# A change to a kernel

A Trainium2 kernel in Tile for eight cores. Each change is traced through the code before it is run; then its result is given, and at the end why.

## The inputs

From the reference program:

~~~python
kernel_name = 'mk_prb_d1_jaxref_r4_d07222'
~~~

The reference program's inputs, by name, type and shape, before any split over the cores:

~~~text
L0_attn_h_t: bfloat16 [8, 1024, 256]
L0_attn_W_DQ: bfloat16 [256, 32]
L0_attn_b_DQ: bfloat16 [32]
L0_attn_W_UQ: bfloat16 [32, 1024]
L0_attn_b_UQ: bfloat16 [1024]
L0_attn_W_DKV: bfloat16 [256, 32]
L0_attn_b_DKV: bfloat16 [32]
L0_attn_W_UK: bfloat16 [32, 1024]
L0_attn_b_UK: bfloat16 [1024]
L0_attn_W_UV: bfloat16 [32, 1024]
L0_attn_b_UV: bfloat16 [1024]
L0_attn_W_QR: bfloat16 [32, 256]
L0_attn_b_QR: bfloat16 [256]
L0_attn_W_KR: bfloat16 [256, 32]
L0_attn_b_KR: bfloat16 [32]
L0_attn_W_O: bfloat16 [1024, 256]
L0_attn_b_O: bfloat16 [256]
L0_ffn_g_info: bfloat16 [12, 2, 256]
L0_ffn_W_qkv: bfloat16 [256, 768]
L0_ffn_W_proj: bfloat16 [256, 256]
L0_ffn_b_proj: bfloat16 [256]
~~~

## The kernel

This version passes the check below. Parts that the changes do not touch are left out, as marked.

~~~python
import math
import concourse.bass as bass
import concourse.tile as tile
from concourse import mybir
from concourse.masks import make_identity
F32 = mybir.dt.float32
F16 = mybir.dt.float16
BF16 = mybir.dt.bfloat16
I32 = mybir.dt.int32
AF = mybir.ActivationFunctionType
ALU = mybir.AluOpType
AX = mybir.AxisListType
NT = 8
NH = 8
FH = 16
SCALE = 1.0 / math.sqrt(160.0)
EPS = 1e-5
EB = 20
SHIFT = 20.0
SLOT = 904.0
def input_shard_spec():
    return {"L0_attn_h_t": (("core_a", "core_b", "hbm"), None, None)}
def kernel(tc, ins, outs):
# ... lines 24 to 28 left out
    with contextlib.ExitStack() as st:
        cp = st.enter_context(tc.sbuf_pool(name="const", bufs=1))
        wp = st.enter_context(tc.sbuf_pool(name="work", bufs=2))
        ep = st.enter_context(tc.sbuf_pool(name="ep", bufs=1))
        ps_s = st.enter_context(tc.psum_pool(name="ps_s", bufs=2))
        ps_m = st.enter_context(tc.psum_pool(name="ps_m", bufs=2))
        ps_a = st.enter_context(tc.psum_pool(name="ps_a", bufs=2))
# ... lines 36 to 43 stand in the diff
        xv = I("h_t")[0].rearrange("(p n) d -> p n d", n=NT)
        nc.sync.dma_start(out=x_sb[:, 0:2, :], in_=xv[:, 0:2, :])
        nc.scalar.dma_start(out=x_sb[:, 2:4, :], in_=xv[:, 2:4, :])
        nc.sync.dma_start(out=x_sb[:, 4:6, :], in_=xv[:, 4:6, :])
# ... lines 48 to 54 left out
        wt0 = ep.tile([128, 2, 1024], BF16, tag="E", bufs=EB, name="wt0")
        wt1 = ep.tile([128, 2, 1024], BF16, tag="E", bufs=EB, name="wt1")
# ... lines 57 to 68 left out
        nc.sync.dma_start(out=qg[:], in_=J("g_info")[0, 0:1, :].broadcast_to([128, 256]))
# ... lines 70 to 76 left out
        wo = ep.tile([128, NH, 256], BF16, tag="E", bufs=EB, name="wo")
# ... lines 78 to 117 left out
        nc.vector.reciprocal(out=rstd[:], in_=std[:])
        nc.vector.scalar_tensor_tensor(out=nmr[:], in0=mv[:, :, 0], scalar=-1.0, in1=rstd[:], op0=ALU.mult, op1=ALU.mult)
        for n in (0, 1, 2, 3, 4, 5, 6, 7):
            eng = nc.vector if n in (0, 1, 2, 6) else nc.gpsimd
# ... lines 122 to 131 left out
        uvT = cp.tile([128, NH, 34], BF16, name="uvT")
        aw = cp.tile([33, NH, 64], F16, name="aw")
        nw = cp.tile([128, 2, 256], F16, name="nw")
        biasb = cp.tile([128, 256], F16, name="biasb")
        def f_wT(src, dst, r):
            p = psa([128, NH, 34], BF16)
            for h in range(NH):
                nc.tensor.transpose(out=p[:, h, 0:r], in_=src[0:r, h * 128:(h + 1) * 128], identity=idb[0:r, 0:r])
            nc.scalar.copy(out=dst[:, :, 0:r], in_=p[:, :, 0:r])
        def f_aw():
            p = psm([33, NH, 32])
            for h in range(NH):
                nc.tensor.matmul(out=p[:, h, :], lhsT=uqT[:, h, 0:33], rhs=ukT[:, h, 0:32], start=True, stop=True)
            nc.vector.tensor_scalar(out=aw[:, :, 0:32], in0=p[:], scalar1=SCALE, scalar2=None, op0=ALU.mult)
            nc.gpsimd.tensor_scalar(out=aw[:, :, 32:64], in0=wqr[0:33, 0:256].rearrange("p (h d) -> p h d", d=32),
                                    scalar1=SCALE, scalar2=0.0, op0=ALU.mult, op1=ALU.add)
        def f_nw(c):
            p = psm([128, 256])
            for j in range(4):
                h = 4 * c + j
                nc.tensor.matmul(out=p[32 * j:32 * j + 32, :], lhsT=uvT[:, h, 0:32], rhs=wo[:, h, :],
                                 start=True, stop=True)
            nc.vector.tensor_copy(out=nw[:, c, :], in_=p[:])
        def f_biasb():
            p = psm([128, 256])
            for h in range(NH):
                nc.tensor.matmul(out=p[:], lhsT=uvT[:, h, 32:33].broadcast_to([128, 128]), rhs=wo[:, h, :], start=(h == 0),
# ... lines 159 to 161 left out
            nc.vector.tensor_copy(out=biasb[:], in_=p[:])
        def tr_quarter(u):
            pt = psm([128, 2, 256], F16)
# ... lines 165 to 168 left out
            nc.vector.tensor_copy(out=xnT[:, :, u * 256:(u + 1) * 256], in_=pt[:])
        qT = cp.tile([128, 4, 1024], F16, name="qT")
        kE = cp.tile([128, 4, 1024], F16, name="kE")
        kO = cp.tile([128, 4, 1024], F16, name="kO")
# ... lines 173 to 179 stand in the diff
            if qk == 0:
                nc.vector.tensor_scalar(out=q_[:, sl], in0=p[:, 0:w], scalar1=c1[:], scalar2=None, op0=ALU.add)
            else:
                if pm:
                    kt = wp.tile([128, 256], F16, tag="kt", name="kt")
                    nc.vector.tensor_copy(out=kt[:], in_=p[:, 0:w])
                    for i, o in enumerate((e_, o_)):
                        nc.gpsimd.tensor_scalar(out=o[:, sl], in0=kt[:], scalar1=mEO[:, i:i + 1],
                                                scalar2=cEO[:, i:i + 1], op0=ALU.mult, op1=ALU.add)
                    return
                nc.vector.tensor_scalar(out=e_[:, sl], in0=p[:, 0:w], scalar1=mEO[:, 0:1], scalar2=cEO[:, 0:1],
                                        op0=ALU.mult, op1=ALU.add)
# ... lines 192 to 194 left out
                else:
                    nc.vector.tensor_scalar(out=o_[:, sl], in0=p[:, 0:w], scalar1=mEO[:, 1:2], scalar2=cEO[:, 1:2],
                                            op0=ALU.mult, op1=ALU.add)
        stage = {}
        def f_up(qk, u):
            if not stage:
                stage[0] = ep.tile([128, 2, 1024], F16, tag="E", bufs=EB, name="stage")
            p = psm([128, 256])
            for k in range(2):
                nc.tensor.matmul(out=p[:], lhsT=wqkv[:, k, qk * 256 + 128:qk * 256 + 256], rhs=xnT[:, k, u * 256:u * 256 + 256],
                                 start=(k == 0), stop=(k == 1))
            nc.vector.tensor_copy(out=stage[0][:, qk, u * 256:u * 256 + 256], in_=p[:])
        def f_fill(i):
            g = 2 + i % 2
            t, a = ((kE, cEO[:, 0:1]), (kO, cEO[:, 1:2]), (qT, c1[:]))[i // 2]
            nc.gpsimd.tensor_scalar(out=t[:, g, :], in0=wqp[:, 0].rearrange("p k h d -> p (k h d)"), scalar1=0.0, scalar2=a, op0=ALU.mult, op1=ALU.add)
        def f_sc(qk):
            for h in range(8):
                t = qT if qk == 0 else kO if h % 2 else kE
                j = 32 * (h % 4)
                nc.sync.dma_start(out=t[j:j + 16, 2 + h // 4, :], in_=stage[0][16 * h:16 * h + 16, qk, :])
# ... lines 216 to 229 left out
        E = {}
        S = {}
        def s_half(m):
# ... lines 233 to 238 left out
            sc = S[m % 2]
            if seq[m][0] == "f":
# ... lines 241 to 248 left out
                nc.scalar.activation(out=et[:, m % 2, :], in_=sc[:], func=AF.Exp, scale=0.25)
            else:
                _, q0, nq, hp, k0, nk = seq[m]
                v = sc[:].rearrange("p (j b q) -> p j b q", j=2, b=nk)
                kk, ko = (kd, 512) if chain else (k2, 0)
                if not chain:
                    for j in range(2):
                        rs = slice(64 * j, 64 * j + 64)
                        nc.tensor.matmul(out=v[:, j, :, :], lhsT=oneK[rs, :],
                                         rhs=mq[rs, hp, None, q0 % 512:q0 % 512 + nq].broadcast_to([64, nk, nq]),
                                         start=True, stop=False, skip_group_check=True)
                for i in range(nk):
                    ks = slice((k0 + i) * 128 - ko, (k0 + i + 1) * 128 - ko)
                    for j in range(2):
                        rs = slice(64 * j, 64 * j + 64)
                        nc.tensor.matmul(out=v[:, j, i, :], lhsT=kk[rs, ks], rhs=q2[rs, hp, q0:q0 + nq],
                                         start=False, stop=True, skip_group_check=True)
                nc.scalar.activation(out=et[:, m % 2, :], in_=sc[:], func=AF.Exp)
        accs = {}
        zall = cp.tile([128, 16, 4, 2, 2], F32, name="zall")
        def av_ffn(m):
# ... lines 270 to 272 left out
            last = kp == 3 and eo == 1
            if first:
                accs["a"] = [psa([128, 512]) for _ in range(2)]
            acc = [a[:, 0:272].rearrange("p (h q s d) -> p h q s d", h=4, q=2, s=2) for a in accs["a"]]
            for b in range(2):
                kb = 2 * kp + b
                for j in range(2):
                    hd = 2 * j + eo
                    for qb in range(2):
                        for r in range(2):
                            rs = slice(64 * r, 64 * r + 64)
                            nc.tensor.matmul(out=acc[r][:, hd, qb, :, :], lhsT=et[rs, j, b, qb * 128:(qb + 1) * 128],
                                             rhs=va[rs, kb, 4 * g + hd, :, :],
                                             start=(first and b == 0 and j == 0 and qb == 0),
                                             stop=(last and b == 1 and j == 1 and qb == 1), skip_group_check=True)
# ... lines 288 to 302 stand in the diff
                                        in1=selq[:, None, 2 * c:2 * c + 2, :].broadcast_to([128, 4, 2, 2]), op=ALU.mult)
                o1 = wp.tile([128, 4, 2, 2, 16], F32, tag="o1", name="o1")
                nc.gpsimd.tensor_tensor(out=o1[:], in0=fs[:, :, :, :, 0:16],
                                        in1=zr[:, :, :, :, None].broadcast_to([128, 4, 2, 2, 16]), op=ALU.mult)
# ... lines 307 to 313 stand in the diff
            nb = nq // 128
            et = E[m // 2][:, m % 2, :].rearrange("p (j b q) -> p j b q", j=2, b=nk)
            first = hp % 2 == 0 and k0 == 0
            last = hp % 2 == 1 and k0 + nk == NT
            if hp == 0 and k0 == 0:
                uns[q0] = wp.tile([128, 2, 256], F16, tag="un", bufs=5, name="un")
            if first:
                accs["a"] = [psa([128, 512]) for _ in range(2)]
            w = 136 * nb
            acc = [a[:, 0:w].rearrange("p (h q d) -> p h q d", h=4, q=nb) for a in accs["a"]]
            for b in range(nk):
                for j in range(2):
                    for qb in range(nb):
                        for r in range(2):
                            rs = slice(64 * r, 64 * r + 64)
                            nc.tensor.matmul(out=acc[r][:, 2 * (hp % 2) + j, qb, :], lhsT=et[rs, j, b, qb * 128:(qb + 1) * 128],
                                             rhs=vm[rs, k0 + b, :], start=(first and b == 0 and j == 0 and qb == 0),
                                             stop=(last and b == nk - 1 and j == 1 and qb == nb - 1), skip_group_check=True)
            if m % 2 == 1:
                E.pop(m // 2)
# ... lines 334 to 351 stand in the diff
            nc.vector.tensor_scalar(out=y[:].bitcast(I32), in0=x[:].bitcast(I32), scalar1=1, scalar2=None,
                                    op0=ALU.logical_shift_right)
            nc.vector.tensor_scalar(out=y[:].bitcast(I32), in0=y[:].bitcast(I32), scalar1=-1, scalar2=0x5F3759DF,
                                    op0=ALU.mult, op1=ALU.add)
            for _ in range(2):
                eng.tensor_tensor(out=t[:], in0=y[:], in1=y[:], op=ALU.mult)
                eng.tensor_tensor(out=t[:], in0=t[:], in1=x[:], op=ALU.mult)
                eng.tensor_scalar(out=t[:], in0=t[:], scalar1=-0.5, scalar2=1.5, op0=ALU.mult, op1=ALU.add)
                eng.tensor_tensor(out=y[:], in0=y[:], in1=t[:], op=ALU.mult)
            return y
        wg = cp.tile([128, 2, 48], F16, name="wg")
        ss = cp.tile([128, NT, FH], F32, name="ss")
        vraw = cp.tile([128, NT, 256], F16, name="vraw")
        bkvr16 = cp.tile([1, 48], F16, name="bkvr16")
        sims = cp.tile([128, 3, NT], F32, name="sims")
        vm = cp.tile([128, NT, 34], F16, name="vm")
        mall = cp.tile([128, 8, 2], F32, name="mall")
        selk = cp.tile([128, NT, 2], F32, name="selk")
        selq = cp.tile([128, NT, 2], F32, name="selq")
        unsel = cp.tile([128, NT, 2], F32, name="unsel")
        va = cp.tile([128, NT, FH, 2, 17], BF16, name="va")
        of = cp.tile([128, NT, 256], F16, name="of")
# ... lines 374 to 376 left out
        def f_wg0():
            qgf = wp.tile([128, 256], F32, tag="qgf", bufs=1, name="qgf")
            nc.gpsimd.tensor_tensor(out=qgf[:], in0=qg[:], in1=qg[:], op=ALU.mult)
            tmps.append(qgf)
            for k in range(2):
                tmp = wp.tile([128, 256], F32, tag="wgt", name="wgt")
                nc.gpsimd.tensor_tensor(out=tmp[:], in0=wqkv[:, k, 0:256], in1=qg[:], op=ALU.mult)
                tmps.append(tmp)
        def f_wg1():
            qss = wp.tile([128, FH], F32, tag="qss", bufs=1, name="qss")
            nc.vector.tensor_reduce(out=qss[:], in_=tmps[0][:].rearrange("p (h d) -> p h d", d=16), axis=AX.X, op=ALU.add)
            tmps.append(rsqrt(qss, [128, FH], "qg", nc.gpsimd))
# ... lines 389 to 417 left out
        def f_v(n):
            p = psm([128, 256])
            for k in range(2):
                nc.tensor.matmul(out=p[:], lhsT=xnT[:, k, n * 128:(n + 1) * 128], rhs=wqkv[:, k, 512:768],
                                 start=(k == 0), stop=(k == 1))
            nc.vector.tensor_copy(out=vraw[:, n, :], in_=p[:])
# ... lines 424 to 447 left out
        def f_mask1():
            pt = psm([2, 128])
            nc.tensor.transpose(out=pt[:], in_=mg[:], identity=id32[:])
            m2 = cp.tile([2, 1], F32, name="m2")
            nc.vector.tensor_reduce(out=m2[:], in_=pt[:], axis=AX.X, op=ALU.max)
            nc.vector.tensor_scalar(out=m22[:], in0=id32[0:2, 0:2], scalar1=m2[:], scalar2=None, op0=ALU.mult)
        def f_mask2():
# ... lines 455 to 467 left out
            for n in range(NT):
                nc.gpsimd.tensor_copy(out=va[:, n, :, :, 16], in_=selk[:, n, None, :].broadcast_to([128, FH, 2]))
                for s in range(2):
                    eng = nc.vector if (s == 0 and (n < 2 or n % 2 == 0)) or (s == 1 and n < 1) else nc.gpsimd
                    eng.tensor_scalar(out=va[:, n, :, s, 0:16],
                                      in0=vraw[:, n, :].rearrange("p (h d) -> p h d", d=16),
                                      scalar1=selk[:, n, s:s + 1], scalar2=0.0, op0=ALU.mult, op1=ALU.add)
# ... lines 475 to 490 left out
        def f_k(u):
            sl = slice(u * 256, (u + 1) * 256)
            p = psm([128, 256])
# ... lines 494 to 496 left out
            if u >= 2:
                so = slice((u - 2) * 256, (u - 1) * 256)
                nc.vector.scalar_tensor_tensor(out=kd[:, so], in0=p[:], scalar=bkv[:], in1=k2[:, so], op0=ALU.add,
                                               op1=ALU.subtract)
        def f_c(u):
            sl = slice(u * 256, (u + 1) * 256)
            p = psm([32, 256])
# ... lines 504 to 506 left out
        def f_q(hp, c):
            sl = slice(c * 256, (c + 1) * 256)
            p = psm([128, 256])
            nc.tensor.matmul(out=p[:], lhsT=aw[:, 2 * hp:2 * hp + 2, :], rhs=cq[:, sl], start=True, stop=True)
            nc.vector.tensor_copy(out=q2[:, hp, sl], in_=p[:])
        nmT = cp.tile([NH, 512], F16, name="nmT")
# ... lines 513 to 524 stand in the diff
                nc.vector.tensor_reduce(out=nm2[:, 2 * hp + j, t:t + 1], in_=ps[j][:], axis=AX.X, op=ALU.max, negate=True)
        nms = {}
        def f_nm(qb):
            nms[qb] = wp.tile([128, NH], F16, tag="nm", name="nm")
            with nc.allow_low_precision(reason="softmax shift rounded to fp16"):
                nc.vector.tensor_reduce(out=nms[qb][:], in_=nmq[qb][:], axis=AX.X, op=ALU.min)
        def f_maxT(qb):
            pt = psm([NH, 128], F16)
            nc.tensor.transpose(out=pt[:], in_=nms[qb][:], identity=id16[:])
            nc.vector.tensor_copy(out=nmT[:, qb % 4 * 128:qb % 4 * 128 + 128], in_=pt[:])
        def f_maxD(c):
            dl = slice(c % 2 * 256, c % 2 * 256 + 256)
            for hp in range(4):
                for j in range(2):
                    nc.sync.dma_start(out=mq[64 * j:64 * j + 1, hp, dl], in_=nmT[2 * hp + j:2 * hp + j + 1, dl])
        flag = cp.tile([1, 1], I32, name="flag")
        gd = {}
        def f_guard1():
            g1 = ep.tile([128, 4, 256], F32, tag="E", bufs=EB, name="g1")
            a, b = g1[:, 0, :], g1[:, 1, :]
            for c in range(4):
                nc.vector.tensor_tensor(
                    out=a.rearrange("p (g c h n s) -> p c g h n s", g=4, c=4, h=4, n=2)[:, c],
                    in0=zall[:].rearrange("p (g c) h n s -> p c g h n s", g=4)[:, c],
                    in1=unsel[:, None, None, 2 * c:2 * c + 2, :].broadcast_to([128, 4, 4, 2, 2]), op=ALU.add)
            nc.vector.tensor_scalar(out=a, in0=a, scalar1=1e-25, scalar2=None, op0=ALU.is_ge)
            nc.vector.tensor_scalar(out=b, in0=zall[:].rearrange("p u h n s -> p (u h n s)"), scalar1=1e30,
                                    scalar2=None, op0=ALU.is_le)
            nc.vector.tensor_tensor(out=a, in0=a, in1=b, op=ALU.mult)
# ... lines 554 to 556 left out
        def f_guard2():
            pt = psm([1, 128])
            nc.tensor.transpose(out=pt[:], in_=gd["ok"][:], identity=id32[:])
            mn = cp.tile([1, 1], F32, name="mn")
            nc.vector.tensor_reduce(out=mn[:], in_=pt[:], axis=AX.X, op=ALU.min)
            nc.vector.tensor_scalar(out=flag[:], in0=mn[:], scalar1=0.5, scalar2=None, op0=ALU.is_lt)
        def f_guard3():
# ... lines 564 to 570 stand in the diff
                w = wp.tile([128, 128], F32, tag="fbw", bufs=1, name="fbw")
                sc = wp.tile([128, 4], F32, tag="fsc", bufs=1, name="fsc")
                o0 = wp.tile([128, 16], F32, tag="fo0", bufs=1, name="fo0")
                for s in range(2):
                    for n in range(NT):
                        nc.vector.tensor_copy(out=w[:], in_=selk[:, n, s:s + 1].broadcast_to([128, 128]))
                        nc.tensor.matmul(out=pA[:, 0:128], lhsT=w[:], rhs=id32[:], start=True, stop=True)
                        nc.vector.tensor_scalar(out=mb[:, s, n * 128:(n + 1) * 128], in0=pA[:, 0:128], scalar1=-1.0,
                                                scalar2=1e30, op0=ALU.add, op1=ALU.mult)
                for g in range(4):
                    for j in range(4):
                        rs = slice(64 * (j // 2), 64 * (j // 2) + 64)
                        kk = kO if j % 2 else kE
                        h = 4 * g + j
                        for n in range(NT):
                            for s in range(2):
                                for t, p in enumerate((pA, pB)):
                                    ts = slice(t * 512, (t + 1) * 512)
                                    nc.tensor.matmul(out=p[:], lhsT=qT[rs, g, n * 128:(n + 1) * 128], rhs=kk[rs, g, ts],
                                                     start=True, stop=True)
                                    nc.vector.tensor_tensor(out=sm[:, ts], in0=p[:], in1=mb[:, s, ts], op=ALU.add)
                                nc.vector.tensor_reduce(out=sc[:, 0:1], in_=sm[:], axis=AX.X, op=ALU.max)
                                nc.vector.tensor_scalar(out=sc[:, 1:2], in0=sc[:, 0:1], scalar1=-0.25, scalar2=None,
                                                        op0=ALU.mult)
                                nc.scalar.activation(out=ee[:, 0, :], in_=sm[:], func=AF.Exp, scale=0.25,
                                                     bias=sc[:, 1:2], accum_out=sc[:, 2:3])
                                pt = pA[:].bitcast(F16)
                                for k in range(NT):
# ... lines 599 to 601 left out
                                for k in range(NT):
                                    nc.tensor.matmul(out=pB[:, 0:16], lhsT=ee[:, 1, k * 128:(k + 1) * 128],
                                                     rhs=vraw[:, k, 16 * h:16 * h + 16], start=(k == 0), stop=(k == NT - 1))
                                nc.vector.reciprocal(out=sc[:, 3:4], in_=sc[:, 2:3])
                                nc.vector.tensor_tensor(out=sc[:, 3:4], in0=sc[:, 3:4], in1=selq[:, n, s:s + 1], op=ALU.mult)
                                if s == 0:
                                    nc.vector.tensor_scalar(out=o0[:], in0=pB[:, 0:16], scalar1=sc[:, 3:4], scalar2=None,
                                                            op0=ALU.mult)
                                else:
                                    nc.vector.scalar_tensor_tensor(out=of[:, n, 16 * h:16 * h + 16], in0=pB[:, 0:16],
# ... lines 612 to 621 left out
        def f_unT(q0, qb, k):
            pt = psm([128, 128], F16)
            nc.tensor.transpose(out=pt[:], in_=uns[q0][:, qb, k * 128:(k + 1) * 128], identity=id16[:])
            uts[q0 // 128 + qb, k] = wp.tile([128, 128], F16, tag="ut", bufs=6, name="ut")
            nc.vector.tensor_copy(out=uts[q0 // 128 + qb, k][:], in_=pt[:])
# ... lines 627 to 634 left out
        def f_xb(i):
            parts[i] = ep.tile([128, 4, 256], F32, tag="E", bufs=EB, name="part")
            nc.gpsimd.tensor_tensor(out=parts[i][:], in0=x_sb[:, 4 * i:4 * i + 4, :],
                                    in1=biasb[:, None, :].broadcast_to([128, 4, 256]), op=ALU.add)
        def f_part(n):
            p = psm([128, 256])
            (mm_mla if n < 4 else mm_ffn)(p, n)
            nc.vector.tensor_tensor(out=parts[n // 4][:, n % 4, :], in0=p[:], in1=parts[n // 4][:, n % 4, :], op=ALU.add)
        def f_out(n):
            p = psm([128, 256])
            (mm_ffn if n < 4 else mm_mla)(p, n)
            res = wp.tile([128, 256], BF16, tag="res", bufs=3, name="res")
            nc.vector.tensor_tensor(out=res[:], in0=p[:], in1=parts[n // 4][:, n % 4, :], op=ALU.add)
            rv = ep.tile([128, 8, 256], BF16, tag="E", bufs=EB, name="rv")
# ... lines 649 to 652 left out
            nc.sync.dma_start(out=out.rearrange("r (p n) d -> p r n d", n=NT)[:, :, n, :], in_=rv[:])
        class Job:
            def __init__(self, slot, dl, pe, banks, dve, f, mode=128, tol=120, key=None, after=(), gap=1, pool=0):
                self.slot, self.dl, self.pe, self.banks, self.dve, self.f, self.mode, self.tol = (
                    slot, dl, pe, banks, dve, f, mode, tol)
                self.key, self.after, self.gap, self.pool = key, after, gap, pool
            def ready(self, m):
                return (self.slot <= m and all(k in done and done[k] + self.gap <= m for k in self.after)
                        and all(avail.get(k, 0) < M["pe"] + 300 for k in self.after))
        jobs = []
        done = {}
# ... lines 664 to 682 stand in the diff
            return t + sw + j.pe <= limit + j.tol
        def run(j):
# ... lines 685 to 691 stand in the diff
            end = dve_ops(M["pe"], j.dve)
            if j.pool:
                M["pool"] = max(M["pool"], end) + j.pool
                avail[j.key] = M["pool"] + 150
# ... lines 696 to 702 stand in the diff
        for u in range(1, 4):
            add(2 * u - 2, 2 * u, 260, 1, [330], lambda u=u: tr_quarter(u))
            add(2 * u - 2, 2 * u, 280, 1, [330, 330], lambda u=u: ffn_qk(0, 1, 256 * u, 256))
        add(2, 7, 280, 1, [330], lambda: ffn_qk(0, 0, 256, 256))
        for n in range(NT):
            add(4, 20, 380, 1, [330], lambda n=n: f_sim(n), tol=250, key=("sim", n), after=["wg"], pool=625)
            add(5 + n, 99, 0, 0, [335], lambda n=n: f_simr(n), key=("simr", n), after=[("sim", n)], gap=1)
        add(0, 99, 0, 0, [160, 160], f_simq, key="simq", after=[("simr", n) for n in range(NT)], gap=0, pool=3500)
        add(0, 99, 0, 0, [200, 200, 70, 70, 70, 100, 330], f_simx, key="simx", after=["simq"], gap=1)
        add(4, 99, 0, 0, [], lambda: [wq_pad(1, qk) for qk in (1, 0)])
        add(0, 2, 0, 0, [335, 130, 130, 60, 60], f_wg1, key="wg1", pool=1900)
        add(2, 9, 0, 0, [335, 335, 80, 80], f_wg2, key="wg", after=["wg1"])
        for i in range(6):
            add(13 + i, 0, 0, 0, [], lambda i=i: f_fill(i), key=("fill", i), after=["wg1"], pool=1085)
        add(12, 99, 0, 0, [], f_memsets)
        for u in range(4):
            add(9 + u, 16 + 2 * u - 1, 280, 1, [330, 330], lambda u=u: ffn_qk(1, 1, 256 * u, 256))
        add(8, 15, 280, 1, [330], lambda: ffn_qk(1, 0, 0, 256))
# ... lines 721 to 738 stand in the diff
            add((18, 40, 62, 80)[u], (40, 60, 82, 100)[u], 280, 1, [330], lambda u=u: f_c(u), key=("c", u))
        fq0 = {0: 22, 1: 50, 2: 72, 3: 90}
        for c in range(4):
            for hp in range(4):
                add(fq0[c] + hp, fq0[c] + 20, 150, 1, [330], lambda hp=hp, c=c: f_q(hp, c), key=("q", hp, c),
                    mode=QM, after=["aw", ("c", c)])
        for g in range(2):
            add(46 + 3 * g, 62 + 8 * g, 280, 1, [330], lambda g=g: ffn_qk(g, 0, 512, 256))
# ... lines 747 to 753 stand in the diff
            return 262 if m > 191 or seq[m][0] == "f" or seq[m][2] == 256 and seq[m][4] >= 4 else 524
        def run_av(m):
            a = M["av"]
            M["av"] += 1
            switch(64)
# ... lines 759 to 772 stand in the diff
                            add(m + 8 + n, 0, 90, 1, [198], lambda n=n: f_ofT(n), key=("oT", n), after=["g3"])
                            add(m + 9 + n, 0, 270, 1, [335],
                                (lambda n=n: f_out(n)) if n < 4 else (lambda n=n: f_part(n)),
                                key=("end" if n < 4 else "part", n),
# ... lines 777 to 792 stand in the diff
                            key=("part" if n < 4 else "end", n),
                            after=[("uT", n, 0), ("uT", n, 1), "xb0"]
                            + ([] if n < 4 else [("part", n)]))
            return fin is not None
        def filler():
            if M["av"] < 192 and not first_av(M["av"]) and "a" in accs:
                for r in range(2):
                    nc.tensor.matmul(out=accs["a"][r][:, 272:400], lhsT=kE[64 * r:64 * r + 64, 0, 0:128],
                                     rhs=qT[64 * r:64 * r + 64, 0, 0:128], start=False, stop=False, skip_group_check=True)
                M["pe"] += 66
        quarter(0)
        f_wg0()
        first.close()
# ... lines 806 to 835 stand in the diff
                        jobs.remove(j)
                        run(j)
                        return 600 if j.pe else 1
                return 0
            def try_av():
                a = M["av"]
                if avail.get("m2", 1e9) > M["pe"] or a > m - 2:
# ... lines 843 to 849 stand in the diff
                    return 0
                run_av(m)
                return 1
            def try_max(ahead):
                if not maxes or m < 24:
                    return 0
                qb, hp, t = maxes[0]
# ... lines 857 to 876 stand in the diff
                    if qb % 2 == 1:
                        add({2: 113, 3: 145}.get(c, 0), first_slot[c] - 3, 0, 0, [], lambda c=c: f_maxD(c),
# ... lines 879 to 885 stand in the diff
            took = [0]
            while True:
                r = [j for j in jobs if j.ready(m)]
                r.sort(key=lambda j: (not (j.key and j.key[0] in ("sim", "simr")), j.dl or 0, j.slot))
                hot = [j for j in r if j.pe == 0 or j.key in ("m1", "m2") or j.dl and j.dl <= m + 2 or m - j.slot > 10]
                M["patience"] = 60
                x = try_job(hot, 150, True)
                if not x and m - M["av"] > max(4, min(33, 33 - (m - 50) * 29 / 95)):
                    x = try_av()
# ... lines 895 to 901 stand in the diff
            if eff < 500 and "a" in accs:
                filler()
        M["m"] = 1000
        while M["av"] < 192 or jobs:
            if M["av"] < 192:
                run_av(192)
            while True:
# ... lines 909 to 914 stand in the diff
        print("MODEL", *[round(x) for x in M["exp"][2:]])
~~~

## The check

Each version is built for the chip and then run in the instruction-level simulator with its race detector on. The run must end, and the outputs must be finite and agree with the reference within bounds. A version can fail by a data race, a semaphore race, a deadlock, NaN or inf, wrong values, a read of memory that it has not written, or a refusal by the build. The simulator fills memory that was never written with NaN and refuses most reads of bytes that still belong to an earlier tile. Tile gives a tile its slot at its first write; tiles of one tag take their slots in the order in which the code first writes them, while other ready work may be reordered; a deadlock over slots is found when the kernel is built.

## Change 1, to the kernel above

~~~diff
--- before.py
+++ after.py
@@ -36,8 +36,17 @@
         PE, ACT, DVE = mybir.EngineType.PE, mybir.EngineType.Activation, mybir.EngineType.DVE
         first = contextlib.ExitStack()
         first.enter_context(tc.manual_schedule(engines={PE, ACT}))
+        mxs = [ps_m.tile([128, 512], F32, tag="mx%d" % i, bufs=1, name="mx") for i in range(2)]
+        turn = [0]
         def psm(shape, dt=F32):
-            return ps_m.tile(shape, dt, tag="mx", name="mx")
+            turn[0] += 1
+            b, hf = turn[0] % 2, turn[0] // 2 % 2
+            v = mxs[b][0:shape[0], 256 * hf:256 * hf + 256]
+            n = math.prod(shape[1:])
+            if dt != F32:
+                v = v.bitcast(dt)
+            v = v[:, 0:n]
+            return v if len(shape) == 2 else v.rearrange("p (a b) -> p a b", a=shape[1])
         def psa(shape, dt=F32):
             return ps_a.tile(shape, dt, tag="acc", name="acc")
         x_sb = cp.tile([128, NT, 256], BF16, name="x_sb")
@@ -173,7 +182,7 @@
         def ffn_qk(g, qk, lo, w, act=False, dst=None, pool=psm, pm=False):
             sl = slice(lo, lo + w)
             q_, e_, o_ = dst or (qT[:, g, :], kE[:, g, :], kO[:, g, :])
-            p = pool([128, 512])
+            p = pool([128, 256])
             for k in range(2):
                 nc.tensor.matmul(out=p[:, 0:w], lhsT=wqp[:, qk, k, 4 * g:4 * g + 4, :], rhs=xnT[:, k, sl],
                                  start=(k == 0), stop=(k == 1))
@@ -288,15 +297,22 @@
             if eo == 1:
                 E.pop(m // 2)
             if last:
-                fa = wp.tile([128, 272], F32, tag="fa", name="fa")
-                nc.vector.tensor_copy(out=fa[:], in_=accs["a"][0][:, 0:272])
-                ft = wp.tile([128, 272], F32, tag="fs", name="fs")
-                nc.vector.tensor_tensor(out=ft[:], in0=accs["a"][1][:, 0:272], in1=fa[:], op=ALU.add)
-                fs = ft[:].rearrange("p (h q s d) -> p h q s d", h=4, q=2, s=2)
-                z = zall[:, 4 * g + c, :, :, :]
-                nc.gpsimd.tensor_copy(out=z, in_=fs[:, :, :, :, 16])
-                zc = wp.tile([128, 4, 2, 2], F32, tag="zc", name="zc")
-                nc.vector.tensor_scalar(out=zc[:], in0=fs[:, :, :, :, 16], scalar1=1e-30, scalar2=None, op0=ALU.max)
+                return norm_ffn(g, c)
+            return None
+        def halves(w):
+            f = [wp.tile([128, 272], F32, tag="fa%d" % i, name="fa") for i in range(2)]
+            for i in range(2):
+                nc.vector.tensor_copy(out=f[i][:, 0:w], in_=accs["a"][i][:, 0:w])
+            ft = wp.tile([128, 272], F32, tag="fs", name="fs")
+            nc.gpsimd.tensor_tensor(out=ft[:, 0:w], in0=f[0][:, 0:w], in1=f[1][:, 0:w], op=ALU.add)
+            return ft
+        def norm_ffn(g, c):
+            fs = halves(272)[:].rearrange("p (h q s d) -> p h q s d", h=4, q=2, s=2)
+            z = zall[:, 4 * g + c, :, :, :]
+            nc.gpsimd.tensor_copy(out=z, in_=fs[:, :, :, :, 16])
+            zc = wp.tile([128, 4, 2, 2], F32, tag="zc", name="zc")
+            nc.gpsimd.tensor_scalar(out=zc[:], in0=fs[:, :, :, :, 16], scalar1=1e-30, scalar2=0.0, op0=ALU.max, op1=ALU.add)
+            def norm():
                 zr = wp.tile([128, 4, 2, 2], F32, tag="zr", name="zr")
                 nc.vector.reciprocal(out=zr[:], in_=zc[:])
                 nc.gpsimd.tensor_tensor(out=zr[:], in0=zr[:],
@@ -307,7 +323,7 @@
                 nc.gpsimd.tensor_tensor(
                     out=of[:, 2 * c:2 * c + 2, 64 * g:64 * g + 64].rearrange("p q (h d) -> p h q d", d=16),
                     in0=o1[:, :, :, 0, :], in1=o1[:, :, :, 1, :], op=ALU.add)
-            return last
+            return norm
         uns = {}
         def av_mla(m):
             _, q0, nq, hp, k0, nk = seq[m]
@@ -334,18 +350,22 @@
             if not last:
                 return None
             hq = hp // 2
-            fa = wp.tile([128, 272], F32, tag="fa", name="fa")
-            nc.vector.tensor_copy(out=fa[:, 0:w], in_=accs["a"][0][:, 0:w])
-            ft = wp.tile([128, 272], F32, tag="fs", name="fs")
-            nc.vector.tensor_tensor(out=ft[:, 0:w], in0=accs["a"][1][:, 0:w], in1=fa[:, 0:w], op=ALU.add)
+            if m < 191:
+                ft = halves(w)
+                eng = nc.gpsimd
+            else:
+                eng = nc.vector
+                ft = wp.tile([128, 272], F32, tag="fs", name="fs")
+                nc.vector.tensor_copy(out=ft[:, 0:w], in_=accs["a"][0][:, 0:w])
+                nc.vector.tensor_tensor(out=ft[:, 0:w], in0=accs["a"][1][:, 0:w], in1=ft[:, 0:w], op=ALU.add)
             fs = ft[:, 0:w].rearrange("p (h q d) -> p h q d", h=4, q=nb)
-            zr = wp.tile([128, 4, nb], F32, tag="zr2", name="zr2")
-            nc.vector.reciprocal(out=zr[:], in_=fs[:, :, :, 32])
-            eng = nc.vector if m == 191 else nc.gpsimd
-            eng.tensor_tensor(
-                out=uns[q0][:, 0:nb, 128 * hq:128 * hq + 128].rearrange("p q (h d) -> p h q d", d=32),
-                in0=fs[:, :, :, 0:32], in1=zr[:, :, :, None].broadcast_to([128, 4, nb, 32]), op=ALU.mult)
-            return q0, nb, hq
+            def norm():
+                zr = wp.tile([128, 4, nb], F32, tag="zr2", name="zr2")
+                nc.vector.reciprocal(out=zr[:], in_=fs[:, :, :, 32])
+                eng.tensor_tensor(
+                    out=uns[q0][:, 0:nb, 128 * hq:128 * hq + 128].rearrange("p q (h d) -> p h q d", d=32),
+                    in0=fs[:, :, :, 0:32], in1=zr[:, :, :, None].broadcast_to([128, 4, nb, 32]), op=ALU.mult)
+            return q0, nb, hq, norm
         def rsqrt(x, shape, tag, eng):
             y = cp.tile(shape, F32, name=tag + "y")
             t = cp.tile(shape, F32, name=tag + "t")
@@ -513,12 +533,12 @@
         nmq = {}
         def f_max(qb, hp, t):
             if qb not in nmq:
-                nmq[qb] = wp.tile([128, NH, 2], F32, tag="nm2", name="nm2")
+                nmq[qb] = wp.tile([128, NH, 4], F32, tag="nm2", name="nm2")
             nm2 = nmq[qb]
-            qs, ts = slice(qb * 128, qb * 128 + 128), slice(t * 512, (t + 1) * 512)
+            qs, ts = slice(qb * 128, qb * 128 + 128), slice(t * 256, (t + 1) * 256)
             ps = {}
             for j in range(2):
-                ps[j] = psm([128, 512])
+                ps[j] = psm([128, 256])
                 rs = slice(64 * j, 64 * j + 64)
                 nc.tensor.matmul(out=ps[j][:], lhsT=q2[rs, hp, qs], rhs=k2[rs, ts], start=True, stop=True)
             for j in range(2):
@@ -564,7 +584,7 @@
             bad = nc.values_load(flag[0:1, 0:1], engines=(mybir.EngineType.PE, mybir.EngineType.Activation,
                                                           mybir.EngineType.DVE))
             with tc.If(bad > 0, preferred_fallthrough_block=False):
-                pA, pB = psm([128, 512]), psm([128, 512])
+                pA, pB = mxs
                 mb = ep.tile([128, 2, 1024], BF16, tag="E", bufs=EB, name="mb")
                 sm = ep.tile([128, 1024], F32, tag="E", bufs=EB, name="fsm")
                 ee = ep.tile([128, 2, 1024], F16, tag="E", bufs=EB, name="fe")
@@ -664,19 +684,19 @@
         avail = {}
         def add(*a, **k):
             jobs.append(Job(*a, **k))
-        M = dict(pe=0.0, dve=0.0, mode=64, exp=[-904.0, -904.0], bank=[0.0, 0.0], acc=0.0, pool=3000.0, av=0, patience=0)
+        M = dict(pe=0.0, dve=0.0, mode=64, exp=[-904.0, -904.0], bank=[0.0] * 4, acc=0.0, pool=3000.0, av=0, patience=0)
         def switch(mode):
             if M["mode"] != mode:
                 M["pe"] += 109
                 M["mode"] = mode
         def dve_ops(t, costs):
             for c in costs:
-                M["dve"] = max(M["dve"], t + 100) + c
+                M["dve"] = max(M["dve"], t + 190) + c
             return M["dve"]
         def fits(j, limit):
             t = M["pe"]
             if j.banks:
-                t = max(t, sorted(M["bank"])[j.banks - 1] + 60)
+                t = max(t, sorted(M["bank"])[j.banks - 1] + 140)
                 if t - M["pe"] > M["patience"]:
                     return False
             sw = 0 if M["mode"] == j.mode or not j.pe else 109 * (2 if j.mode == 128 else 1)
@@ -685,7 +705,7 @@
             if j.pe:
                 switch(j.mode)
             if j.banks:
-                M["pe"] = max(M["pe"], sorted(M["bank"])[j.banks - 1] + 60)
+                M["pe"] = max(M["pe"], sorted(M["bank"])[j.banks - 1] + 140)
             M["pe"] += j.pe
             j.f()
             done[j.key] = M["m"]
@@ -696,7 +716,7 @@
             if j.banks:
                 bk = sorted(M["bank"])
                 for i in range(j.banks):
-                    bk[i] = end if j.banks == 1 else end - 600 * (j.banks - 1 - i)
+                    bk[i] = end if j.banks == 1 else end - 331 * (j.banks - 1 - i)
                 M["bank"] = bk
         QM = 64
         first_slot = {0: 96, 1: 128, 2: 160, 3: 176}
@@ -721,18 +741,18 @@
         add(12, 23, 280, 1, [330], lambda: ffn_qk(1, 0, 256, 256))
         for qk in (1, 0):
             for u in range(4):
-                add(8, 24, 280, 1, [330], lambda qk=qk, u=u: f_up(qk, u), key=("up", qk, u))
-            add(8, 28, 0, 0, [], lambda qk=qk: f_sc(qk), key=("sc", qk), after=[("up", qk, u) for u in range(4)] + [("fill", i) for i in range(6)])
+                add(8, 27, 280, 1, [330], lambda qk=qk, u=u: f_up(qk, u), key=("up", qk, u))
+            add(8, 29, 0, 0, [], lambda qk=qk: f_sc(qk), key=("sc", qk), after=[("up", qk, u) for u in range(4)] + [("fill", i) for i in range(6)])
         for n in range(NT):
-            add(12 + n, 99, 280, 1, [330], lambda n=n: f_v(n), tol=200, key=("v", n))
+            add(10 + n, 22 + n, 280, 1, [330], lambda n=n: f_v(n), tol=200, key=("v", n))
         MK = 16
         add(MK, 99, 0, 0, [85], f_mask0, key="m0", after=["simx"], gap=5)
-        add(MK + 1, 99, 60, 1, [200, 130], f_mask1, key="m1", after=["m0"])
-        add(MK + 2, 99, 60, 1, [70, 130, 200, 80, 80, 18, 18, 196, 196, 196, 196, 196, 80], f_mask2, key="m2", after=["m1"] + [("v", n) for n in range(NT)], pool=5000)
-        add(16, 30, 150, 1, [330], f_aw, key="aw")
-        add(17, 36, 300, 1, [330], lambda: f_nw(0), tol=200, key="nw0")
-        add(18, 36, 300, 1, [330], lambda: f_nw(1), tol=200, key="nw1")
-        add(17, 40, 1310, 1, [330], f_biasb, tol=700, key="biasb")
+        add(MK + 1, 32, 60, 1, [200, 130], f_mask1, key="m1", after=["m0"])
+        add(MK + 2, 34, 60, 1, [70, 130, 200, 80, 80, 18, 18, 196, 196, 196, 196, 196, 80], f_mask2, key="m2", after=["m1"] + [("v", n) for n in range(NT)], pool=5000)
+        add(20, 34, 150, 1, [330], f_aw, key="aw")
+        add(46, 90, 300, 1, [330], lambda: f_nw(0), tol=200, key="nw0")
+        add(47, 90, 300, 1, [330], lambda: f_nw(1), tol=200, key="nw1")
+        add(48, 94, 1310, 1, [330], f_biasb, tol=700, key="biasb")
         for u in range(4):
             add(16 + u, 40, 280, 1, [330, 330], lambda u=u: f_k(u), key=("k", u))
         for u in range(4):
@@ -747,7 +767,7 @@
             add(80 + g, (111, 119)[g], 280, 1, [330], lambda g=g: ffn_qk(g, 0, 768, 256))
         add(99, 0, 0, 0, [], lambda: f_xb(0), key="xb0", after=["biasb"])
         add(140, 0, 0, 0, [], lambda: f_xb(1), key="xb1")
-        maxes = [(qb, hp, t) for qb in range(NT) for hp in range(4) for t in range(2)]
+        maxes = [(qb, hp, t) for qb in range(NT) for hp in range(4) for t in range(4)]
         def first_av(a):
             return seq[a][3] == 0 and seq[a][4] == 0 if seq[a][0] == "f" else seq[a][3] % 2 == 0 and seq[a][4] == 0
         def s_cost(m):
@@ -759,14 +779,16 @@
             if seq[a][0] == "f":
                 _, g, c, kp, eo = seq[a]
                 if first_av(a):
-                    M["pe"] = max(M["pe"], M["acc"] + 60)
+                    M["pe"] = max(M["pe"], M["acc"] + 140)
                 M["pe"] += 205
                 last = av_ffn(a)
                 if last:
                     M["acc"] = dve_ops(M["pe"], [348, 348])
-                    dve_ops(0, [80, 169])
+                    M["pool"] = max(M["pool"], M["acc"]) + 1100
+                    avail["fs", a], done["fs", a] = M["pool"] + 150, m
+                    add(m + 1, 0, 0, 0, [169], last, key=("rec", a), after=[("fs", a)], pool=1250)
                     if g == 3 and c == 3:
-                        add(m + 2, 0, 0, 0, [270] * 4 + [200] * 3 + [335], f_guard1, key="g1")
+                        add(m + 2, 0, 0, 0, [270] * 4 + [200] * 3 + [335], f_guard1, key="g1", after=[("rec", a)])
                         add(m + 5, 0, 60, 1, [198, 69], f_guard2, key="g2", after=["g1"], gap=3)
                         add(m + 7, 0, 0, 0, [], f_guard3, key="g3", after=["g2"], gap=2)
                         for n in range(NT):
@@ -777,16 +799,20 @@
                                 after=[("oT", n), "xb1"] + ([("part", n)] if n < 4 else []))
                 return last
             if first_av(a):
-                M["pe"] = max(M["pe"], M["acc"] + 60)
+                M["pe"] = max(M["pe"], M["acc"] + 140)
             M["pe"] += 205
             fin = av_mla(a)
             if fin:
                 M["acc"] = dve_ops(M["pe"], [348, 348])
-                dve_ops(0, [80] if a < 191 else [80, 335])
-                q0, nb, hq = fin
+                if a < 191:
+                    M["pool"] = max(M["pool"], M["acc"]) + 700
+                avail["fs", a], done["fs", a] = M["pool"] + 150, m
+                q0, nb, hq, norm = fin
+                add(m + 1, 0, 0, 0, [110] if a < 191 else [110, 335], norm, key=("rec", a), after=[("fs", a)],
+                    pool=625 * (a < 191))
                 for qb in range(nb):
                     n = q0 // 128 + qb
-                    add(m + 1, 0, 50, 1, [140], lambda q0=q0, qb=qb, hq=hq: f_unT(q0, qb, hq), key=("uT", n, hq))
+                    add(m + 1, 0, 50, 1, [140], lambda q0=q0, qb=qb, hq=hq: f_unT(q0, qb, hq), key=("uT", n, hq), after=[("rec", a)])
                     if hq == 1:
                         add(m + 2, 0, 270, 1, [335],
                             (lambda n=n: f_part(n)) if n < 4 else (lambda n=n: f_out(n)),
@@ -806,30 +832,32 @@
         st.enter_context(tc.manual_schedule(engines={PE, ACT, DVE}))
         for m in range(192):
             M["m"] = m
-            while "m2" in done and m - M["av"] > 2 * (EB - 2 - (m >= 96) - (m >= 136) - 3 * (m > 160)):
+            while "m2" in done and m - M["av"] > 2 * (EB - 2 - ("biasb" not in done) - (m >= 96) - (m >= 136) - 3 * (m > 160)):
                 run_av(m)
             while True:
                 late = [j for j in jobs if j.dl and j.dl <= m]
                 if not late:
                     break
-                j = next(j for j in late if all(k in done for k in j.after))
+                j = next((j for j in late if all(k in done and avail.get(k, 0) < M["pe"] + 300 for k in j.after)), None)
+                if j is None:
+                    break
                 jobs.remove(j)
                 run(j)
             switch(64)
-            M["pe"] = max(M["pe"], M["exp"][-2] + 60) + s_cost(m)
+            M["pe"] = max(M["pe"], M["exp"][-2] + 140) + s_cost(m)
             if seq[m][0] == "m":
                 assert ("mD", seq[m][1] // 256) in done
                 assert all(("q", hp, seq[m][1] // 256) in done for hp in range(4))
             s_half(m)
-            M["exp"].append(max(M["exp"][-1], M["pe"] + 70) + SLOT)
+            M["exp"].append(max(M["exp"][-1], M["pe"] + 190) + SLOT)
             ncost = s_cost(m + 1)
-            limit = max(M["exp"][-1], M["exp"][-2] + 60 + ncost) - ncost - 80
+            limit = max(M["exp"][-1] - 190, M["exp"][-2] + 140 + ncost) - ncost
             eff = 0
             def try_job(js, tol, hot=False):
                 wait = [j for j in js if j.pe and j.banks == 1]
                 batch = hot or M["mode"] == 128
                 if not batch and len(wait) > 1:
-                    t = max(M["pe"], max(M["bank"]) + 60)
+                    t = max(M["pe"], sorted(M["bank"])[1] + 140)
                     batch = t + 218 + wait[0].pe + wait[1].pe <= limit + tol + 100
                 for j in js:
                     if j.pe == 0 or batch and fits(j, limit + tol):
@@ -843,7 +871,9 @@
                     return 0
                 t = M["pe"]
                 if first_av(a):
-                    t = max(t, M["acc"] + 60)
+                    t = max(t, M["acc"] + 140)
+                    if t - M["pe"] > M["patience"]:
+                        return 0
                 if M["mode"] == 128:
                     t += 109
                 if t + 205 > limit + (300 if m - a > 35 else 0):
@@ -857,20 +887,20 @@
                 c = qb // 2
                 if ("q", hp, c) not in done or ("k", 3) not in done:
                     return 0
-                left = len(maxes) - 16 * (3 - c)
-                forced = m + left + 7 >= first_slot[c]
-                behind = 64 - len(maxes) < aim(m)
+                left = len(maxes) - 32 * (3 - c)
+                forced = m + left / 2 + 7 >= first_slot[c]
+                behind = 128 - len(maxes) < aim(m)
                 if not forced and not (behind or ahead and M["dve"] < limit):
                     return 0
-                if forced and took[0] >= 1:
+                if forced and took[0] >= 2:
                     return 0
-                job = Job(0, 0, 270, 2, [598, 598], lambda: f_max(qb, hp, t), mode=64)
+                job = Job(0, 0, 140, 2, [331, 331], lambda: f_max(qb, hp, t), mode=64)
                 if not forced and (M["dve"] > limit + 1200 or not fits(job, limit + (100 if behind else 0))):
                     return 0
                 took[0] += 1
                 maxes.pop(0)
                 run(job)
-                if hp == 3 and t == 1:
+                if hp == 3 and t == 3:
                     add(m + 1, first_slot[c] - 5, 0, 0, [85], lambda qb=qb: f_nm(qb), key=("nm", qb))
                     add(m + 2, first_slot[c] - 4, 60, 1, [67], lambda qb=qb: f_maxT(qb), key=("mT", qb),
                         after=[("nm", qb)])
@@ -879,7 +909,7 @@
                             key=("mD", c), after=[("mT", qb - 1), ("mT", qb)])
                 return 512
             def aim(m):
-                pts = ((0, 0), (30, 0), (88, 24), (120, 38), (152, 55), (168, 64), (999, 64))
+                pts = ((0, 0), (34, 0), (162, 128), (999, 128))
                 for (a, u), (e, v) in zip(pts, pts[1:]):
                     if a <= m < e:
                         return u + (v - u) * (m - a) / (e - a)
@@ -895,7 +925,7 @@
                 x = x or try_max(False) or try_job(r, 0) or try_av() or try_max(True)
                 if not x:
                     M["patience"] = 2000
-                    x = try_max(False) or try_job(r, 0)
+                    x = try_max(False) or try_job(r, 0) or try_av()
                 if not x:
                     break
                 eff += x
@@ -909,6 +939,7 @@
                 M["m"] += 10
                 j = next((j for j in jobs if j.ready(M["m"])), None)
                 if j is None:
+                    M["pe"] += 100 * (M["av"] == 192)
                     break
                 jobs.remove(j)
                 run(j)
~~~

### Trace

1. Hunks in order.
 - psm: no longer a rotating tile of tag mx, but a view of 256 fp32 columns in one of two persistent tiles, tags mx0 and mx1.
 - ffn_qk: its PSUM view shrinks from 512 to 256 columns.
 - av_ffn: splits into halves (tags fa0, fa1, fs), norm_ffn (zall, zc) and a deferred closure norm (zr, o1, of).
 - av_mla: likewise, with a separate form for m == 191.
 - f_max: key blocks of 256 and nm2 of [128, NH, 4].
 - f_guard3: takes pA, pB = mxs.
 - The host model: four bank entries, larger latencies, new job slots and deadlines, "rec" jobs, 128 maxes, a late loop that may break, an E budget with biasb, and a tail that advances pe.

2. psm by hand.
 - Turn 1 gives bank 1 half 0, turn 2 bank 0 half 1, turn 3 bank 1 half 1, turn 4 bank 0 half 0, turn 5 bank 1 half 0 again.
 - A half is 1024 bytes, at offset 0 or 1024 of a 2 KiB bank, so no view crosses a bank.
 - `tr_quarter` asks [128, 2, 256] F16. 256 fp32 columns bitcast to 512 F16 columns, exactly n = 512, then `a=2`.
 - `f_aw` asks [33, 8, 32], n = 256. `f_maxT` asks [8, 128] F16, n = 128 of 512. `f_mask1` and `f_guard2` ask 128.
 - Printed 512-wide requests were in ffn_qk, f_max and f_guard3, and all three are edited. The printed ffn_qk calls use w = 256.
 - Calls in left-out lines, such as f_sim with its 380 ns of matmul, cannot be measured here.

3. Two halves share a bank, so does a `start=True` in one spoil the other?
 - The Trainium skill on PSUM says first_mm clears written-bits over the whole bank by quadrant, not the data. Only an open group would lose its sum.
 - PE is in manual order and each printed job issues its whole group before another psm call: f_biasb's matmuls, f_v's two, f_part's.
 - f_max takes two views, but consecutive turns always fall in different banks. No open group is crossed.

4. Can PE write half 1 while DVE reads half 0, a PSUM collision?
 - Both halves are one tile, and Tile serializes two engines on one bank within a tensor. PE therefore waits for the DVE read, which costs the hoped-for overlap but not correctness.
 - Two TensorE writes from different row tiles into one bank are ordered only by the queue. f_max has `rs = slice(64 * j, 64 * j + 64)`, with j = 0 and 1 in different banks. The next write to that bank is two turns later.
 - By then the DVE reduce of the earlier half stands between them in program order, so the later matmul waits on the read, and the read waits on the earlier matmul. Closed.

5. PSUM space: ps_m held tag mx with two buffers and now holds mx0 and mx1 with `bufs=1`, still two banks.

6. f_max columns: t runs 0..3, ts = 0:256 up to 768:1024, and `nm2[:, 2 * hp + j, t:t + 1]` fills all of [128, 8, 4] over 4 hp, 2 j and 4 t.
 - f_nm reduces the last axis with min, giving [128, 8].
 - The trigger is `if hp == 3 and t == 3`, the last tuple of a qb. No unwritten column is read.
 - nm2 rotates over two buffers. f_nm(qb) is a pe == 0 job from m + 1, hence hot, while sixteen maxes of qb + 1 come before qb + 2. At about one max per slot, f_nm(0) precedes the first reduce of qb 2 on DVE.

7. `halves` operands: the copies have one PSUM input each, and the gpsimd add reads only SBUF, so GpSimd never touches PSUM. zc is a gpsimd max then add of 0.0 on SBUF. At m == 191 the vector add has in0 in PSUM and in1 in SBUF, which is legal, and its in-place output is identical to in1 element for element.

8. Does the deferred norm read a rotated buffer? fs, zc, g, c, w, nb, eng and q0 are locals of each call, so the closure holds its own. The tile ft stays held until norm's last read.
 - Could that deadlock? fs has two buffers. The third halves waits for the first norm on Pool, and a fifth halves' DVE copies could block through fa.
 - A rec is pe == 0, slot m + 1, ready when `avail["fs", a]` is below pe + 300. One FFN block is eight AVs, at least 1640 ns, against a modelled Pool cost of 1100 + 1250 per block. At one AV per slot of 904 the block lasts 7232 ns. Four recs do not pile up.
 - Pool is outside manual_schedule, so an add lacking its slot does not hold back a ready norm.

9. Program order of `of` and `uns`. f_unT now has `after=[("rec", a)]`. f_ofT follows g3, g2, g1, and g1 follows the last FFN rec.
 - Earlier FFN recs have smaller slots and smaller avail, since M["pool"] only grows. They come first in both the sorted list and the tail's list order. zall is written in norm_ffn itself, before g1 in program order. Closed.

10. E slots, EB = 20. wo is now held until f_nw and f_biasb, at slots 46 to 48 with deadlines 90 and 94.
 - The bound becomes 2 * (20 - 2 - 1) = 34 while biasb is missing. At m = 36, run_av goes until av = 2, so pairs 1..18 hold 18 slots. With wo that is 19, within 20. After biasb the bound is 36 without wo.
 - Before m2 is done no AV runs. At m = 37, pairs 0..18 plus wo are 20; at m = 38 it would be 21 and the exponential would wait for an AV behind it on PE.
 - m2 has deadline 34. Modelled Pool work before simx is 3000 + 1900 + 8 * 625 + 3500 + 6 * 1085, about 20 us, or slot 22; gaps of 5 and 1 follow. m2 thus falls near 30 to 34. The margin is a few slots, but holds on this arithmetic. Other early E tenants are in left-out lines.

11. mq reuse: maxD(2) overwrites chunk 0's columns, but its slot 113 is unchanged, so the quicker aim curve cannot move it earlier. By aim, 96 maxes are done near m = 130 and first_slot[2] is 160; all 128 near 162 against 176. The mD assert is met.

12. Late loop and tail: `if j is None: break` ends the loop when a dependency is not yet available. In the tail, `M["pe"] += 100 * (M["av"] == 192)` lets avail conditions come true, and M["m"] grows by 10, so jobs drain.

13. Space: fa becomes two tags, adding 272 * 4 * 2 = 2176 bytes per partition. nm2 grows by 64 bytes per buffer before padding. The total cannot be formed from the printed lines.

14. Weighing: no certain fault is met. The riskiest new access is a half-bank write beside a read of the other half, closed by both halves lying in one persistent tile `mxs[b]` whose bank accesses Tile orders. Remaining doubts are a wider psm request in unseen lines and the E margin around m2. The forecast is a pass.

Verdict before the run: it passes the check (chance of passing: 70 in 100).

### Result

The version passed the check.

## Why change 1 passed

A near version was refused by the build:

~~~text
ValueError: Not enough space for pool "ps_a" with 4 kb per partition, max_allocated=0 in MemoryType.PSUM. There was 0 banks left
Pool allocated at kernel.py:43
~~~

From that version to this one:

~~~diff
--- before.py
+++ after.py
@@ -37,8 +37,15 @@
         first = contextlib.ExitStack()
         first.enter_context(tc.manual_schedule(engines={PE, ACT}))
+        mxs = [ps_m.tile([128, 512], F32, tag="mx%d" % i, bufs=1, name="mx") for i in range(2)]
         turn = [0]
         def psm(shape, dt=F32):
             turn[0] += 1
-            return ps_m.tile(shape, dt, tag="mx%d" % (turn[0] % 2), name="mx")
+            b, hf = turn[0] % 2, turn[0] // 2 % 2
+            v = mxs[b][0:shape[0], 256 * hf:256 * hf + 256]
+            n = math.prod(shape[1:])
+            if dt != F32:
+                v = v.bitcast(dt)
+            v = v[:, 0:n]
+            return v if len(shape) == 2 else v.rearrange("p (a b) -> p a b", a=shape[1])
         def psa(shape, dt=F32):
             return ps_a.tile(shape, dt, tag="acc", name="acc")
@@ -578,5 +585,5 @@
                                                           mybir.EngineType.DVE))
             with tc.If(bad > 0, preferred_fallthrough_block=False):
-                pA, pB = psm([128, 512]), psm([128, 512])
+                pA, pB = mxs
                 mb = ep.tile([128, 2, 1024], BF16, tag="E", bufs=EB, name="mb")
                 sm = ep.tile([128, 1024], F32, tag="E", bufs=EB, name="fsm")
~~~

The break closest to hand was PSUM space, at the new `psm`. In the earlier kernel `psm` drew tag `mx` from `ps_m`, opened with `bufs=2`: two banks. A tag owns its own set of slots and PSUM tiles are padded to a bank.

The near version used `tag="mx%d" % (turn[0] % 2)` and left the buffer count to the pool: two tags times two slots, four banks. Halving the view does not help, since padding still takes a bank per slot.

The message says `ps_a` needs 4 kb per partition, two banks of 2 KiB, and that 0 were left. With eight banks in all and four in `ps_m`, `ps_s` must hold the other four (its tile call is not printed, so this is inferred). The total was 4 + 4 + 2 = 10.

This version makes `mxs` once with `bufs=1`: two tags, one slot each, 4 + 2 + 2 = 8. Halves are then addressed inside those tiles, and `pA, pB = mxs` gives the fallback its full banks without another slot. The rule comes from Tile's description of tags and padding, and the message confirms it.

On a chip. No chip run of this version is shown, and a pass in the simulator leaves that open.

The trace in hindsight. The forecast was right. Step 5 holds the deciding fact, "still two banks", though it did not add up `ps_s` and `ps_a`; step 14 ranked the half-bank access as riskier instead.

Step 10 is false in "Other early E tenants are in left-out lines": `wt0`, `wt1` and `stage` are printed with tag `E`. `stage` lives until `f_sc`, deadline 29. By m = 29 there are at most 15 pairs, plus `wo` and `stage`, 17 of 20, or 18 if `wt1` is still held. The last use of `wt0` is not printed, `wt1` is read as `wqr` until `f_aw`, deadline 34, and the late loop may now break before a late job has run, so this count supports the conclusion without proving it; the build that passed does.

Step 2 left unseen requests open, and steps 8 and 10 rest on modelled pace and modelled Pool time. The pass settles, for this build and simulator, that no slot deadlock, overwide view or bank overflow occurs.

To carry over. When a rotating PSUM tag is split into several tags, multiply the tags by the buffer count each one inherits, in whole banks, and add every PSUM pool that is open at the same time against the eight banks. Making the views smaller frees nothing while each slot is padded to a bank.
